# A change to a kernel

A Trainium2 kernel in raw Bass. Each change is traced through the code before it is run; then its result is given, and at the end why.

## The inputs

From the reference program:

~~~python
kernel_name = 'mk_recurrent_d2_jaxref_r8_53f242'
~~~

The reference program's inputs, by name, type and shape:

~~~text
L0_attn_x: float32 [8, 512, 128]
L0_attn_Wq: float32 [2, 128, 128]
L0_attn_Wk: float32 [128, 128]
L0_attn_Wv: float32 [128, 128]
L0_attn_Wo: float32 [128, 256]
L0_ffn_router_w: float32 [8, 128]
L0_ffn_w1_w: float32 [8, 512, 128]
L0_ffn_w1_b: float32 [8, 512]
L0_ffn_w2_w: float32 [8, 128, 512]
L0_ffn_w2_b: float32 [8, 128]
L0_ffn_wg_w: float32 [8, 512, 128]
L0_ffn_wg_b: float32 [8, 512]
L1_attn_conv_w: float32 [128, 7]
L1_attn_norm1_w: float32 [128]
L1_attn_norm2_w: float32 [128]
L1_attn_Wdecay: float32 [128, 128]
L1_attn_bdecay: float32 [128]
L1_attn_Wgate: float32 [128, 128]
L1_attn_bgate: float32 [128]
L1_attn_state_scale: float32 []
L1_attn_Wk: float32 [128, 32]
L1_attn_M: float32 [32, 32]
L1_attn_Wmem: float32 [32, 128]
L1_attn_mem_scale: float32 []
L1_attn_Wc: float32 [384, 128]
L1_attn_bc: float32 [128]
L1_attn_Wup: float32 [128, 512]
L1_attn_Wg: float32 [128, 512]
L1_attn_Wdown: float32 [512, 128]
L1_ffn_weight: float32 [128, 128]
L1_ffn_aux_weight1: float32 [128, 128]
L1_ffn_aux_weight2: float32 [128, 128]
L1_ffn_bias: float32 [128]
~~~

## The kernel

This version passes the check below. Parts that the changes do not touch are left out, as marked.

~~~python
from contextlib import ExitStack
import numpy as np
import concourse.bass as bass
from concourse import mybir
F32 = mybir.dt.float32
BF16 = mybir.dt.bfloat16
U32 = mybir.dt.uint32
I32 = mybir.dt.int32
ALU = mybir.AluOpType
ACT = mybir.ActivationFunctionType
AX = mybir.AxisListType
P = 128
NSEQ, SEQ = 8, 512
TPS = SEQ // P
NT = NSEQ * TPS
E, F = 8, 512
FC = F // P
TAPS = 7
PAD = TAPS - 1
SLOT_TILES = 2 * ((2 * NT + E - 1 + 1) // 2)
SLOTS = SLOT_TILES * P
LN_EPS, RMS_EPS = 1e-5, 1e-6
DECAY_LO, DECAY_HI = 0.05, 0.95
CUM_FLOOR = 1e-7
STEPS = [(3, 0), (0, 0), (3, 1), (0, 1), (2, 0), (1, 0), (2, 1), (1, 1)]
NS = len(STEPS)
ROUTE_AFTER = [[0], [], [], [1], [2], [3], [4], [5]]
NB = NSEQ - 2
LOCAL = 4
CONV_PARTS = LOCAL + 1, LOCAL + 2
COMBINE_AFTER = {2: 0, 3: 1, 6: 2, 7: 3}
C_ID, C_MASK, C_LOW, C_RESET, C_TILE, C_THR, C_EXP = 0, 128, 256, 384, 640, 640 + SLOT_TILES, 672 + SLOT_TILES
C_ALL = C_EXP + E
V_N1, V_N2, V_BDEC, V_BGATE, V_BC, V_BF, V_CONV, V_ALL = 0, 1, 2, 3, 4, 5, 6, 6 + TAPS
def build(nc, t, out):
    ctx = ExitStack()
    with ctx:
        def sb(name, shape, dt=F32):
            return ctx.enter_context(nc.sbuf_tensor(name, shape, dt))
        def sem(name):
            return ctx.enter_context(nc.semaphore(name))
        X = sb("X", [P, NT, P])
        XN = sb("XN", [P, NT, P])
        XNT = sb("XNT", [P, NT * P])
        SA = sb("SA", [P, NT, P])
        WGE = sb("WGE", [P, E, F])
        W1E = sb("W1E", [P, E, F])
        W2E = sb("W2E", [P, E, FC, P])
        BGE = XN[:].rearrange("p (e c) d -> p e (c d)", e=E)
        B1E = sb("B1E", [P, E, F])
        B2E = sb("B2E", [P, E, P])
        CST = sb("CST", [P, C_ALL])
        VEC = sb("VEC", [P, V_ALL])
        WQK = sb("WQK", [P, 3, P])
        ROUT = sb("ROUT", [P, E])
        VO = sb("VO", [P, 3, P])
        CVO = sb("CVO", [P, 2, P])
        YO = [sb(f"YO{u}", [P, P]) for u in range(2)]
        ROPE = sb("ROPE", [P, 4, SEQ])
        W3 = sb("W3", [P, 8, P])
        WMT = sb("WMT", [P, 32])
        MWK = sb("MWK", [32, 32 + P])
        WUP = sb("WUP", [P, F])
        WGT = sb("WGT", [P, F])
        WDN = sb("WDN", [P, FC, P])
        SCL = sb("SCL", [P, 2])
        TAPW = sb("TAPW", [P, TAPS, P])
        WST = sb("WST", [P, P])
        GF = sb("GF", [P, P])
        CHN = sb("CHN", [P, 3, P])
        HB = sb("HB", [P, 2])
        BFC = sb("BFC", [P, 3, P], BF16)
        ONB = sb("ONB", [P, P], BF16)
        HALF = sb("HALF", [P, NT])
        MEAN = sb("MEAN", [P, 1])
        MV = sb("MV", [P, NT, 2])
        VE = sb("VE", [P, NT])
        RSTD = sb("RSTD", [P, NT])
        NMR = sb("NMR", [P, NT])
        GATE = sb("GATE", [P, 2, NT])
        SLOT = sb("SLOT", [P, 2, NT], U32)
        TEXP = sb("TEXP", [P, SLOT_TILES], I32)
        ARENA = 9776
        AR = sb("AR", [P, ARENA])
        class Region:
            def __init__(self, over=AR, size=ARENA):
                self.at, self.over, self.size = 0, over, size
            def take(self, *shape):
                n = int(np.prod(shape))
                v = self.over[:, self.at:self.at + n]
                self.at += n
                assert self.at <= self.size, self.at
                if len(shape) == 2:
                    v = v.rearrange("p (a b) -> p a b", a=shape[0])
                if len(shape) == 3:
                    v = v.rearrange("p (a b c) -> p a b c", a=shape[0], b=shape[1])
                return v
        r = Region(W2E[:].rearrange("p e c d -> p (e c d)"), E * F)
        r1 = Region(W1E[:].rearrange("p e f -> p (e f)"), E * F)
        ST = r.take(NT, 6)
        LG = r.take(NT, E)
        MX = r.take(NT, 8)
        IX = r.take(NT, 8).bitcast(U32)
        IXF = r.take(NT, 2)
        SH = r.take(NT, E)
        SUME = r.take(NT)
        DIF = r.take(NT)
        OH = r.take(2, NT * E)
        MB = r.take(NT * E // 2).bitcast(BF16)
        TOT = r.take(E, NT)
        INC = r.take(E, NT)
        EXC = r.take(E, NT)
        CMP = r.take(E, NT)
        TCN = r.take(E)
        CTL = r.take(E)
        BAS = r.take(E)
        POS = r.take(NT, E)
        PIC = r.take(NT, E)
        SLF = r.take(2, NT)
        CM2 = r1.take(SLOT_TILES, E)
        TEF = r1.take(SLOT_TILES)
        ONES = r1.take(E)
        CNT = r1.take(2, NT * E)
        ZERO = r1.take(9 * P)
        rb = Region()
        XB = rb.take(2, SEQ)
        QT, U = [], []
        for u in range(2):
            if u == 1:
                kept_in_c = rb.at
            QT.append([rb.take(SEQ) for _ in range(3)])
            U.append(rb.take(TPS, 2 * P))
        RT1 = rb.take(SEQ)
        RT2 = rb.take(SEQ)
        PR = [rb.take(SEQ) for _ in range(2)]
        PT = [rb.take(SEQ) for _ in range(2)]
        O0 = [rb.take(P) for _ in range(4)]
        NM = rb.take(NS)
        DEN = rb.take(NS)
        RD = rb.take(NS)
        rc = Region()
        rc.at = kept_in_c
        XG = [rc.take(P) for _ in range(2)]
        XT = [rc.take(P) for _ in range(2)]
        ZB = [rc.take(F) for _ in range(2)]
        TB = [rc.take(F) for _ in range(2)]
        HT = [rc.take(F) for _ in range(2)]
        free = [w[:, e, :] for w in (WGE, B1E) for e in range(E)]
        def take():
            return free.pop(0)
        XNT1 = take()
        DEC = take()
        GTE = take()
        STA = take()
        MIX = take()
        SQR = take()
        H2 = take()
        G1 = take()
        OF = take()
        LOC = take()
        CLP = take()
# ... lines 162 to 168 left out
        UU = W1E[:, 0:FC, :]
        SIL = W1E[:, FC:FC + 2, :]
        HP1 = W2E[:].rearrange("p e c d -> p (e c d)")[:, 0:PAD + SEQ]
        CUM = W2E[:].rearrange("p e c d -> p (e c d)")[:, 2 * SEQ:3 * SEQ + 1]
        Y0 = XN
        Y1 = XNT[:].rearrange("p (n d) -> p n d", d=P)
        B = [ctx.enter_context(nc.psum_tensor(f"bank{i}", [P, 512], F32)) for i in range(8)]
        slots_x = nc.dram_tensor("slots_x", [SLOTS, P], F32, kind="Internal").ap()
        slots_y = nc.dram_tensor("slots_y", [SLOTS, P], F32, kind="Internal").ap()
# ... lines 178 to 244 left out
        d_y1, d_mo, d_g0, d_sg, d_x1, d_mv, d_r, d_xn, d_tr, d_xnt, d_ht = (
            sem(n) for n in ("d_y1", "d_mo", "d_g0", "d_sg", "d_x1", "d_mv", "d_r", "d_xn", "d_tr", "d_xnt", "d_ht"))
        d_dg, d_td, d_tg, d_cum, d_w, d_v, d_sta, d_comb, d_taps, d_mix, d_sq, d_ss, d_sse, d_rs, d_bc, d_h2 = (
            sem(n) for n in ("d_dg", "d_td", "d_tg", "d_cum", "d_w", "d_v", "d_sta", "d_comb", "d_taps", "d_mix",
                             "d_sq", "d_ss", "d_sse", "d_rs", "d_bc", "d_h2"))
        d_f1, d_fg, d_g, d_u, d_sil, d_uu, d_dn, d_s, d_of, d_ot, d_out, d_st = (
# ... lines 251 to 255 left out
        d_loc0 = sem("d_loc0")
        d_loc = sem("d_loc")
        d_dec = sem("d_dec")
        d_pool = sem("d_pool")
# ... lines 260 to 262 left out
        def gate_bank(b):
            return 0 if isinstance(b, int) and b == 0 else 2
# ... lines 265 to 270 left out
        def _(sp):
# ... lines 272 to 276 left out
            for name, dst, count in (("wqk", WQK, ld_attn), ("vo", VO, ld_attn), ("rope", ROPE, ld_attn),
                                     ("vec", VEC, ld_l1), ("w3", W3, ld_l1), ("wmt", WMT, ld_l1)):
                sp.dma_start(dst[:], t[name]).then_inc(count, 16)
            sp.dma_start(MWK[:, 0:32], t["m"]).then_inc(ld_l1, 16)
            sp.dma_start(MWK[:, 32:], t["wkt"]).then_inc(ld_l1, 16)
            sp.dma_start(SCL[:], t["scl"].partition_broadcast(P)).then_inc(ld_l1, 16)
            def stage(b, u):
                sp.dma_start(XB[:, u, :], XNT[:, bass.ds(b * SEQ, SEQ)]).then_inc(xb_ld[u], 16)
# ... lines 285 to 313 left out
            def store_slots(j, u):
                sp.dma_start(slots_y_t[:, bass.ds(j, 1), :], YO[u][:, None, :]).then_inc(c_st[u], 16)
# ... lines 316 to 326 left out
        def _(pool):
# ... lines 328 to 340 left out
            pool.wait_ge(ld_l1, 16 * N_L1)
            pool.tensor_scalar(WST[:], W3[:, 3, :], SCL[:, 0:1], 0.5, ALU.mult, ALU.mult).then_inc(w_ready, 1)
            pool.tensor_scalar(HB[:], VEC[:, V_BDEC:V_BGATE + 1], 0.5, None, ALU.mult).then_inc(w_ready, 1)
            pool.wait_ge(zero_out, 16 * 8)
# ... lines 345 to 360 left out
            pool.wait_ge(c_y, SLOT_TILES)
            def gather(b, lo=0, hi=TPS):
                for n in range(b * TPS + lo, b * TPS + hi):
                    for k, y in ((0, Y0), (1, Y1)):
                        pool.indirect_dma_start(
                            out=y[:, n, :], out_offset=None, in_=slots_y,
                            in_offset=bass.IndirectOffsetOnAxis(ap=SLOT[:, k, n:n + 1], axis=0)).then_inc(d_gat[b], 16)
            own = [0]
            def link(ins):
                own[0] += 1
                ins.then_inc(d_pool, 1)
                pool.wait_ge(d_pool, own[0])
            def front(b):
                tiles = slice(b * TPS, (b + 1) * TPS)
                pool.wait_ge(d_g0, b + 1)
                pool.tensor_tensor(Y0[:, tiles, :], Y0[:, tiles, :], SA[:, tiles, :], ALU.mult).then_inc(d_sg, 1)
            def scales(b):
                pool.wait_ge(d_mv, b + 1)
                link(pool.tensor_scalar(R1, MV1[:, :, 1], LN_EPS, None, ALU.add))
                link(pool.tensor_tensor(R1, R1, HALF[:, 0:TPS], ALU.pow))
                link(pool.tensor_tensor(R2, R1, R1, ALU.mult))
                link(pool.tensor_tensor(R2, R2, MV1[:, :, 1], ALU.mult))
                link(pool.tensor_scalar(R2, R2, RMS_EPS, None, ALU.add))
                link(pool.tensor_tensor(R2, R2, HALF[:, 0:TPS], ALU.pow))
                pool.tensor_tensor(RH, R1, R2, ALU.mult).then_inc(d_r, 1)
            def update(b):
                pool.wait_ge(d_w, b + 1)
                pool.tensor_tensor(GTE, GTE, CLP, ALU.mult).then_inc(d_v, 1)
            def rms(b):
                pool.wait_ge(d_sse, b + 1)
                pool.tensor_tensor(RS, SSE, HALF[:, 0:TPS], ALU.pow).then_inc(d_rs, 1)
            def gathered(b):
                pool.wait_ge(d_gat[b], 16 * 2 * TPS)
                pool.sem_inc(d_got, 1)
# ... lines 395 to 420 left out
        def _(pe):
            pe.wait_ge(ld_const, 16 * N_CONST)
            def router(b):
                pe.wait_ge(a_xnt, b + 1)
                for i in range(TPS):
                    n = b * TPS + i
                    m = n % (NT // 2)
                    mm = pe.matmul(B[6 + 2 * b // NSEQ][:, m * E:(m + 1) * E], XNT[:, n * P:(n + 1) * P], ROUT[:],
                                   start=True, stop=True)
                mm.then_inc(a_lg, 1)
            def transposes(b):
                pe.wait_ge(a_xn, b + 1)
                pe.wait_ge(a_xn2, b + 1)
                if b >= 2:
                    pe.wait_ge(a_xnt, b - 1)
                for i in range(TPS):
                    mm = pe.transpose(B[4 + b % 2][:, i * P:(i + 1) * P], XN[:, b * TPS + i, :], ident)
                mm.then_inc(a_tr, 1)
            def value_output():
                pe.wait_ge(ld_attn, 16 * N_ATTN)
                for h in range(2):
                    mm = pe.matmul(B[2][:, h * P:(h + 1) * P], VO[:, 0, :], VO[:, 1 + h, :], start=True, stop=True)
                mm.then_inc(vo_done, 1)
# ... lines 444 to 458 left out
            def xb_count(b, u):
                return (b - u) * 8 + 16
            def scores(b, u, k):
                i, h = STEPS[k]
                if k == 0:
                    pe.wait_ge(qk_done, 3 * b + 3)
                n = NS * b + k
                if not (isinstance(b, int) and n < 2):
                    pe.wait_ge(exp_done, n - 1)
                bank = B[2 + k % 2]
                pe.matmul(bank[:, 0:(i + 1) * P], QT[u][h][:, i * P:(i + 1) * P], QT[u][2][:, 0:(i + 1) * P],
                          start=True, stop=False)
                pe.matmul(bank[:, i * P:(i + 1) * P], identb, maskb, start=False, stop=True).then_inc(s_full, 1)
            def turn(b, k):
                i, h = STEPS[k]
                n = NS * b + k
                pe.wait_ge(exp_done, n + 1)
                if not (isinstance(b, int) and n < 2):
                    pe.wait_ge(pt_done, n - 1)
                for j in range(i + 1):
                    mm = pe.transpose(B[4 + k % 2][:, j * P:(j + 1) * P], PR[k % 2][:, j * P:(j + 1) * P], ident)
                mm.then_inc(t_done, 1)
# ... lines 481 to 497 left out
            def count():
                pe.wait_ge(r_m, 1)
                pe.wait_ge(one_set, 1)
                pe.wait_ge(prep, 3)
                pe.wait_ge(proj_free, 5)
                pe.matmul(B[0][:, 0:NT * E], lowb, MB, start=True, stop=True)
                pe.matmul(B[0][:, NT * E:2 * NT * E], ONB[:], MB, start=True, stop=True).then_inc(r_cnt, 1)
            def attend(b, u, first=False, last=False):
                for k in range(NS):
                    scores(b, u, k)
# ... lines 508 to 519 left out
            def finish(b):
                turn(b, NS - 1)
                weigh(b, 1, NS - 2)
                weigh(b, 1, NS - 1)
            def composite(step):
                if step == 0:
                    pe.wait_ge(ld_l1, 16 * N_L1)
                    pe.wait_ge(a_xnt, NSEQ)
                    pe.matmul(B[3][0:32, 0:P], WMT[:], W3[:, 4, :], start=True, stop=True).then_inc(w_t1, 1)
                    pe.matmul(B[4][:, 0:P], W3[:, 5, :], W3[:, 6, :], start=True, stop=True).then_inc(w_f1, 1)
                if step == 1:
                    pe.wait_ge(w_c1, 1)
                    pe.matmul(B[3][0:32, P:2 * P], MWK[:, 0:32], CHN[0:32, 0, :], start=True, stop=True
                              ).then_inc(w_t2, 1)
                    pe.wait_ge(w_d1, 1)
                    pe.matmul(B[4][:, P:2 * P], W3[:, 7, :], CHN[:, 2, :], start=True, stop=True).then_inc(w_f2, 1)
                if step == 2:
                    pe.wait_ge(w_c2, 1)
# ... lines 538 to 552 left out
                    project(0, 0, 3)
            pe.wait_ge(w_c3, 1)
            pe.wait_ge(w_gf, 1)
            pe.wait_ge(r_lg, 2)
            attend(0, 0, first=True)
            with pe.Fori(0, NB // 2 - 1) as i:
                attend(i * 2 + 1, 1)
                attend(i * 2 + 2, 0)
            attend(NB - 1, 1)
            finish(NB - 1)
            def c_turn(j, u):
                pe.wait_ge(c_ld[u], (j - u) * 8 + 16)
                if not (isinstance(j, int) and j < 1):
                    pe.wait_ge(c_xt, j)
                pe.transpose(B[0][:, 0:P], XG[u], ident).then_inc(c_tr, 1)
            def c_up(j, u, w, bank, free, full, e, wait):
                if wait:
                    pe.wait_ge(c_xt, j + 1)
                if not (isinstance(j, int) and j < 2):
                    pe.wait_ge(free, j - 1)
                pe.matmul(B[bank + u][:], XT[u], w[:, bass.ds(e, 1), :], start=True, stop=True).then_inc(full, 1)
            def c_hturn(j, u):
                pe.wait_ge(c_hid, j + 1)
                if not (isinstance(j, int) and j < 2):
                    pe.wait_ge(c_ht, j - 1)
                for c in range(FC):
                    mm = pe.transpose(B[5 + u][:, c * P:(c + 1) * P], TB[u][:, c * P:(c + 1) * P], ident)
                mm.then_inc(c_htr, 1)
            def c_down(j, u, e):
                pe.wait_ge(c_ht, j + 1)
                if not (isinstance(j, int) and j < 1):
                    pe.wait_ge(c_yo, j)
                for c in range(FC):
                    mm = pe.matmul(B[7][:, 0:P], HT[u][:, c * P:(c + 1) * P],
                                   W2E[:, bass.ds(e, 1), c, :], start=(c == 0), stop=(c == FC - 1))
                mm.then_inc(c_y, 1)
            e_next, e_this, e_last, e_old = (pe.alloc_register(f"pe_expert_{n}") for n in
                                             ("next", "this", "last", "old"))
            def c_step(j, u, last=False):
                e = pe.snap(e_this, min_val=0, max_val=E - 1)
                e_down = pe.snap(e_old, min_val=0, max_val=E - 1)
                if not last:
                    c_turn(j + 1, 1 - u)
                c_up(j, u, WGE, 1, c_z, c_g, e, True)
                if not last:
                    pe.reg_load(e_next, TEXP[0:1, bass.ds(j + 1, 1)])
                c_up(j, u, W1E, 3, c_t, c_h, e, False)
                if not (isinstance(j, int) and j < 1):
                    c_hturn(j - 1, 1 - u)
                if not (isinstance(j, int) and j < 2):
                    c_down(j - 2, u, e_down)
                pe.reg_mov(e_old, e_last)
                pe.reg_mov(e_last, e_this)
                if not last:
                    pe.reg_mov(e_this, e_next)
            pe.wait_ge(ld_moe, 16 * N_MOE)
            pe.wait_ge(exp_done, NS * NB)
            pe.wait_ge(pt_done, NS * NB)
            pe.wait_ge(o_done, TPS * NB)
            pe.wait_ge(proj_free, 4 * (NB + 1))
            pe.reg_load(e_this, TEXP[0:1, 0:1])
            pe.reg_mov(e_last, e_this)
            pe.reg_mov(e_old, e_this)
            c_turn(0, 0)
            c_step(0, 0)
            c_step(1, 1)
            c_step(2, 0)
            with pe.Fori(1, SLOT_TILES // 2 - 1) as i:
                c_step(i * 2 + 1, 1)
                c_step(i * 2 + 2, 0)
            c_step(SLOT_TILES - 1, 1, last=True)
            c_hturn(SLOT_TILES - 1, 1)
            c_down(SLOT_TILES - 2, 0, pe.snap(e_old, min_val=0, max_val=E - 1))
            c_down(SLOT_TILES - 1, 1, pe.snap(e_last, min_val=0, max_val=E - 1))
            def d_turn(b):
                pe.wait_ge(d_xn, b + 1)
                if not (isinstance(b, int) and b == 0):
                    pe.wait_ge(d_xnt, b)
                    pe.wait_ge(d_ht, b)
                if isinstance(b, int) and b == 0:
                    pe.wait_ge(proj_free, 4 * NSEQ)
                elif isinstance(b, int) and b == 1:
                    pe.wait_ge(d_tg, 1)
                for i in range(TPS):
                    pe.transpose(B[0][:, i * P:(i + 1) * P], XN1[:, i, :], ident)
                for i in range(TPS):
                    mm = pe.transpose(B[1][:, i * P:(i + 1) * P], HS1[:, i, :], ident)
                mm.then_inc(d_tr, 1)
            def d_gates(b):
                pe.wait_ge(d_ht, b + 1)
                bank = gate_bank(b)
                if bank == 0:
                    pe.wait_ge(d_xnt, 1)
                else:
                    pe.wait_ge(d_tg, b)
                    if not (isinstance(b, int) and b == 1):
                        pe.wait_ge(d_sil, FC * (b - 1))
                        pe.wait_ge(d_uu, FC * (b - 1))
                pe.matmul(B[bank][:], W3[:, 0, :], HP1[:, PAD:], start=True, stop=True)
                pe.matmul(B[bank + 1][:], W3[:, 1, :], HP1[:, PAD:], start=True, stop=True).then_inc(d_dg, 1)
            def d_conv(b, lo, hi):
                if lo == LOCAL and not (isinstance(b, int) and b == 0):
                    pe.wait_ge(d_mix, b)
                for j in range(lo, hi):
                    pe.matmul(B[4][:], TAPW[:, j, :], HP1[:, j:j + SEQ], start=(j == LOCAL), stop=False)
                if hi == TAPS:
                    pe.wait_ge(d_loc, (LOCAL - 1) * (b + 1))
                    pe.matmul(B[4][:], W3[:, 2, :], LOC, start=False, stop=False).then_inc(d_taps, 1)
            def d_state(b):
                pe.wait_ge(d_sta, b + 1)
                pe.matmul(B[4][:], WST[:], STA, start=False, stop=True).then_inc(d_comb, 1)
            def d_ffn1(b):
                pe.wait_ge(d_xnt, b + 1)
                if not (isinstance(b, int) and b == 0):
                    pe.wait_ge(d_uu, FC * b)
                pe.matmul(B[6][:], GF[:], XNT1, start=True, stop=True).then_inc(d_f1, 1)
            def d_squares(b):
                pe.wait_ge(d_sq, b + 1)
                if not (isinstance(b, int) and b == 0):
                    pe.wait_ge(d_s, b)
                for i in range(TPS):
                    mm = pe.matmul(B[7][:, i:i + 1], SQR[:, i * P:(i + 1) * P], MEAN[:], start=True, stop=True)
                mm.then_inc(d_ss, 1)
            def d_roots(b):
                pe.wait_ge(d_rs, b + 1)
                for i in range(TPS):
                    mm = pe.matmul(B[7][:, i * P:(i + 1) * P], RS[:, i:i + 1].broadcast_to([P, P]), ident,
                                   start=True, stop=True)
                mm.then_inc(d_bc, 1)
            def d_up(b, c, last=False):
                n = FC * b + c
                if c == 0:
                    pe.wait_ge(d_h2, b + 1)
                    if not (isinstance(b, int) and b == 0):
                        pe.wait_ge(d_out, b)
                elif c == 1:
                    if not last:
                        pe.wait_ge(d_tg, b + 2)
                else:
                    pe.wait_ge(d_sil, n - 1)
                pe.matmul(B[5 - 3 * (c % 2)][:], WGT[:, c * P:(c + 1) * P], H2, start=True, stop=True
                          ).then_inc(d_g, 1)
                if c == 0:
                    pe.wait_ge(d_act, b + 1)
                elif c > 1:
                    pe.wait_ge(d_uu, n - 1)
                pe.matmul(B[6 - 3 * (c % 2)][:], WUP[:, c * P:(c + 1) * P], H2, start=True, stop=True
                          ).then_inc(d_u, 1)
            def d_down(b, c):
                pe.wait_ge(d_uu, FC * b + (c + 1))
                mm = pe.matmul(B[7][:], WDN[:, c, :], UU[:, c, :], start=(c == 0), stop=(c == FC - 1))
                if c == FC - 1:
                    mm.then_inc(d_dn, 1)
            def d_back(b):
                pe.wait_ge(d_of, b + 1)
                pe.wait_ge(d_sil, FC * b + FC)
                for i in range(TPS):
                    mm = pe.transpose(B[5][:, i * P:(i + 1) * P], OF[:, i * P:(i + 1) * P], ident)
                mm.then_inc(d_ot, 1)
            def d_step(b, first=False, last=False):
                d_conv(b, CONV_PARTS[1], TAPS)
                d_state(b)
                if not last:
                    d_turn(b + 1)
                if not first:
                    d_back(b - 1)
                d_squares(b)
                if not last:
                    d_gates(b + 1)
                    d_conv(b + 1, LOCAL, CONV_PARTS[0])
                d_roots(b)
                d_ffn1(b)
                if not last:
                    d_conv(b + 1, *CONV_PARTS)
                d_up(b, 0)
                d_up(b, 1, last)
                d_down(b, 0)
                d_up(b, 2)
                d_down(b, 1)
                d_up(b, 3)
                d_down(b, 2)
                d_down(b, 3)
            pe.wait_ge(c_yo, SLOT_TILES)
            pe.wait_ge(c_ht, SLOT_TILES)
            pe.wait_ge(ld_up, 16 * N_UP)
            pe.wait_ge(w_ready, 3)
            pe.wait_ge(prep, 3)
            attend(NB, 0, first=True)
            attend(NB + 1, 1, last=True)
            finish(NB + 1)
            pe.wait_ge(exp_done, NS * NSEQ)
            pe.wait_ge(pt_done, NS * NSEQ)
            pe.wait_ge(o_done, TPS * NSEQ)
            d_conv(0, LOCAL, CONV_PARTS[1])
            d_step(0, first=True)
            with pe.Fori(1, NSEQ - 1) as b:
                d_step(b)
            d_step(NSEQ - 1, last=True)
            d_back(NSEQ - 1)
        @block.vector
        def _(dve):
            own = [0]
            def link(ins):
                own[0] += 1
                ins.then_inc(dve_own, 1)
                dve.wait_ge(dve_own, own[0])
            def stats(b):
                dve.wait_ge(ld_x[b], 16)
                for n in range(b * TPS, (b + 1) * TPS):
                    s = dve.bn_stats(ST[:, n, :], X[:, n, :])
                link(s)
                for n in range(b * TPS, (b + 1) * TPS):
                    s = dve.bn_aggr(MV[:, n, :], ST[:, n, :])
                s.then_inc(a_mv, 1)
            def normalise(b):
                dve.wait_ge(a_rstd, 2 * b + 1)
                for n in range(b * TPS, b * TPS + 2):
                    s = dve.tensor_scalar(XN[:, n, :], X[:, n, :], MV[:, n, 0:1], RSTD[:, n:n + 1], ALU.subtract,
                                          ALU.mult)
                s.then_inc(a_xn, 1)
            stats(0)
            for b in range(NSEQ):
                if b + 1 < NSEQ:
                    stats(b + 1)
                dve.wait_ge(a_mv, b + 1)
                normalise(b)
            dve.wait_ge(ld_const, 16 * N_CONST)
            dve.tensor_copy(BFC[:].rearrange("p a b -> p (a b)"), CST[:, 0:3 * P]).then_inc(prep, 1)
            def by_expert(v):
                return v.rearrange("p (n e) -> p n e", e=E)
            def top_two(half):
                dve.wait_ge(a_lg, NSEQ // 2 * (half + 1))
                tiles = slice(half * NT // 2, (half + 1) * NT // 2)
                dve.tensor_copy(LG[:, tiles, :], by_expert(B[6 + half][:, 0:NT // 2 * E])).then_inc(r_lg, 1)
                dve.wait_ge(r_lg, half + 1)
                for n in range(NT)[tiles]:
                    s = dve.max(MX[:, n, :], LG[:, n, :])
                link(s)
                for n in range(NT)[tiles]:
                    s = dve.max_index(IX[:, n, :], MX[:, n, :], LG[:, n, :])
                link(s)
            def route(part):
                if part == 0:
                    dve.tensor_tensor(SH, LG, MX[:, :, 0:1].broadcast_to([P, NT, E]), ALU.subtract)
                    dve.tensor_tensor(DIF, MX[:, :, 1], MX[:, :, 0], ALU.subtract).then_inc(r_sh, 1)
                    link(dve.tensor_copy(IXF, IX[:, :, 0:2]))
                    iexp = CST[:, None, C_EXP:C_EXP + E].broadcast_to([P, NT, E])
                    for k in range(2):
                        s = dve.tensor_tensor(by_expert(OH[:, k, :]), iexp,
                                              IXF[:, :, k:k + 1].broadcast_to([P, NT, E]), ALU.is_equal)
                    link(s)
                    dve.tensor_tensor(MB, OH[:, 0, :], OH[:, 1, :], ALU.add).then_inc(r_m, 1)
                if part == 1:
                    dve.wait_ge(r_exp, 1)
                    link(dve.tensor_reduce(SUME, SH, AX.X, ALU.add))
                    link(dve.reciprocal(GATE[:, 0, :], SUME))
                    dve.tensor_tensor(GATE[:, 1, :], DIF, GATE[:, 0, :], ALU.mult)
                if part == 2:
                    dve.wait_ge(r_cnt_out, 1)
                    link(dve.tensor_copy(TOT, CNT[:, 1, :].rearrange("p (n e) -> p e n", e=E)))
                    link(dve.tensor_tensor_scan(INC.rearrange("p e n -> p (e n)"), CST[:, C_RESET:C_RESET + NT * E],
                                                TOT.rearrange("p e n -> p (e n)"), 0.0, ALU.mult, ALU.add))
                    link(dve.tensor_tensor(EXC, INC, TOT, ALU.subtract))
                if part == 3:
                    link(dve.tensor_tensor(CMP, INC[:, :, NT - 1:NT].broadcast_to([P, E, NT]),
                                           CST[:, None, C_THR:C_THR + NT].broadcast_to([P, E, NT]), ALU.is_gt))
                    link(dve.tensor_reduce(TCN, CMP, AX.X, ALU.add))
                    dve.wait_ge(prep, 3)
                    link(dve.tensor_tensor_scan(CTL, ONES, TCN, 0.0, ALU.mult, ALU.add))
                    link(dve.tensor_tensor(BAS, CTL, TCN, ALU.subtract))
                    link(dve.tensor_scalar(BAS, BAS, float(P), None, ALU.mult))
                if part == 4:
                    link(dve.tensor_tensor(POS, by_expert(CNT[:, 0, :]), EXC.rearrange("p e n -> p n e"), ALU.add))
                    link(dve.tensor_tensor(POS, POS, BAS[:, None, :].broadcast_to([P, NT, E]), ALU.add))
                    for k in range(2):
                        link(dve.tensor_tensor(PIC, POS, by_expert(OH[:, k, :]), ALU.mult))
                        link(dve.tensor_reduce(SLF[:, k, :], PIC, AX.X, ALU.add))
# ... lines 830 to 850 left out
            def combine(b, c):
                k = {0: 2, 1: 3, 2: 6, 3: 7}[c]
                i, _ = STEPS[k]
                dve.wait_ge(pv_done, NS * b + (k + 1))
                dve.wait_ge(rd_done, NS * b + (k + 1))
                dve.wait_ge(o0_done, TPS * b + (c + 1))
                reg = B[6 + k % 2][:, 0:P]
                dve.scalar_tensor_tensor(out=SA[:, bass.ds(b * TPS + i, 1), :].rearrange("p a d -> p (a d)"), in0=reg,
                                         scalar=RD[:, k:k + 1], in1=O0[c], op0=ALU.mult, op1=ALU.add
                                         ).then_inc(o_done, 1)
            def row_max(b, k):
                i, _ = STEPS[k]
                dve.wait_ge(s_full, NS * b + (k + 1))
                dve.tensor_reduce(NM[:, k:k + 1], B[2 + k % 2][:, 0:(i + 1) * P], AX.X, ALU.max,
                                  negate=True).then_inc(max_done, 1)
            def denominator(b, k):
                dve.wait_ge(exp_done, NS * b + (k + 1))
                dve.reciprocal(RD[:, k:k + 1], DEN[:, k:k + 1]).then_inc(rd_done, 1)
            def attend(b, u, first=False, last=False):
                for k in range(NS):
                    row_max(b, k)
# ... lines 872 to 898 left out
            def finish(b):
                denominator(b, NS - 1)
                combine(b, 2)
                combine(b, 3)
# ... lines 903 to 915 left out
            def c_out(j, u, e):
                dve.wait_ge(c_y, j + 1)
                if not (isinstance(j, int) and j < 2):
                    dve.wait_ge(c_st[u], (j - u) * 8)
                dve.tensor_tensor(YO[u][:, None, :], B[7][:, None, 0:P], B2E[:, bass.ds(e, 1), :], ALU.add
                                  ).then_inc(c_yo, 1)
            e_next, e_this, e_last, e_old, e_oldest = (dve.alloc_register(f"dve_expert_{n}") for n in
                                                       ("next", "this", "last", "old", "oldest"))
            def c_step(j, u, last=False):
                first = isinstance(j, int) and j < 2
                e = dve.snap(e_this, min_val=0, max_val=E - 1)
# ... lines 927 to 968 left out
            def tiles(b):
                return bass.ds(b * TPS, TPS)
            def d_front1(b):
                dve.wait_ge(d_y1, b + 1)
                dve.wait_ge(d_got, b + 1)
                for i in range(TPS):
                    n = b * TPS + i
                    y = Y0[:, bass.ds(n, 1), :].rearrange("p a d -> p (a d)")
                    s = dve.scalar_tensor_tensor(out=y, in0=y, scalar=GATE[:, 0, bass.ds(n, 1)],
                                                 in1=Y1[:, bass.ds(n, 1), :].rearrange("p a d -> p (a d)"),
                                                 op0=ALU.mult, op1=ALU.add)
                s.then_inc(d_mo, 1)
            def d_early_gate(b):
                dve.wait_ge(d_th, b + 1)
                y = Y0[:, tiles(b), :]
                dve.scalar_tensor_tensor(out=y, in0=SIL[:, b, :].rearrange("p (i d) -> p i d", d=P), scalar=1.0, in1=y,
                                         op0=ALU.add, op1=ALU.mult).then_inc(d_g0, 1)
            def d_front2(b):
                dve.wait_ge(d_sg, b + 1)
                early = isinstance(b, int) and b < 2
                dve.scalar_tensor_tensor(out=X[:, tiles(b), :], in0=Y0[:, tiles(b), :], scalar=0.5 if early else 1.0,
                                         in1=X[:, tiles(b), :], op0=ALU.mult, op1=ALU.add).then_inc(d_x1, 1)
                dve.wait_ge(d_zero, 3)
                dve.wait_ge(d_x1, b + 1)
                for i in range(TPS):
                    s = dve.bn_stats(ST1[:, i, :], X[:, bass.ds(b * TPS + i, 1), :].rearrange("p a d -> p (a d)"))
                s.then_inc(d_own, 1)
                dve.wait_ge(d_zero, 3)
                if not (isinstance(b, int) and b == 0):
                    dve.wait_ge(d_r, b)
                dve.wait_ge(d_own, b + 1)
                for i in range(TPS):
                    s = dve.bn_aggr(MV1[:, i, :], ST1[:, i, :])
                s.then_inc(d_mv, 1)
            def d_front3(b):
                dve.wait_ge(d_mv, b + 1)
                dve.wait_ge(d_r, b + 1)
                if not (isinstance(b, int) and b == 0):
                    dve.wait_ge(d_tr, b)
                for i in range(TPS):
                    x = X[:, bass.ds(b * TPS + i, 1), :].rearrange("p a d -> p (a d)")
                    dve.tensor_scalar(XN1[:, i, :], x, MV1[:, i, 0:1], R1[:, i:i + 1], ALU.subtract, ALU.mult)
                    s = dve.tensor_scalar(HS1[:, i, :], x, MV1[:, i, 0:1], RH[:, i:i + 1], ALU.subtract, ALU.mult)
                s.then_inc(d_xn, 1)
            def d_decay(b):
                dve.wait_ge(d_td, b + 1)
                dve.tensor_scalar(DEC, DEC, 2 * DECAY_LO - 1, 2 * DECAY_HI - 1, ALU.max, ALU.min).then_inc(d_dec, 1)
                dve.wait_ge(d_dec, 2 * b + 1)
                dve.tensor_scalar(DEC, DEC, 0.5, 0.5, ALU.mult, ALU.add).then_inc(d_dec, 1)
            def d_cumulate(b):
                dve.wait_ge(d_dec, 2 * b + 2)
                dve.tensor_tensor_scan(CUM[:, 1:], DEC, ZERO1, 1.0, ALU.mult, ALU.add).then_inc(d_cum, 1)
            def d_update(b):
                dve.wait_ge(d_tg, b + 1)
                dve.scalar_tensor_tensor(out=GTE, in0=GTE, scalar=1.0, in1=HP1[:, PAD:], op0=ALU.add, op1=ALU.mult)
                dve.wait_ge(d_cum, b + 1)
                dve.tensor_scalar(CLP, CUM[:, 0:SEQ], 1.0 / CUM_FLOOR, 1.0, ALU.mult, ALU.min).then_inc(d_w, 1)
            def d_scan(b):
                dve.wait_ge(d_v, b + 1)
                if not (isinstance(b, int) and b == 0):
                    dve.wait_ge(d_comb, b)
                dve.tensor_tensor_scan(STA, GTE, DEC, 0.0, ALU.add, ALU.mult).then_inc(d_sta, 1)
            def d_mixed(b):
                dve.wait_ge(d_comb, b + 1)
                dve.scalar_tensor_tensor(out=MIX, in0=B[4][:], scalar=VEC[:, V_BC:V_BC + 1], in1=XNT1, op0=ALU.add,
                                         op1=ALU.add).then_inc(d_mix, 1)
            def d_meansq(b):
                dve.wait_ge(d_ss, b + 1)
                if not (isinstance(b, int) and b == 0):
                    dve.wait_ge(d_rs, b)
                dve.tensor_scalar(SSE, B[7][:, 0:TPS], RMS_EPS, None, ALU.add).then_inc(d_sse, 1)
            def d_local(b, j):
                dve.wait_ge(d_loc0, b + 1)
                if not (isinstance(b, int) and b == 0 and j == 1):
                    dve.wait_ge(d_loc, (LOCAL - 1) * b + (j - 1))
                dve.scalar_tensor_tensor(out=LOC, in0=HP1[:, j:j + SEQ], scalar=VEC[:, V_CONV + j:V_CONV + j + 1],
                                         in1=LOC, op0=ALU.mult, op1=ALU.add).then_inc(d_loc, 1)
            def d_h2_of(b):
                dve.wait_ge(d_bc, b + 1)
                dve.wait_ge(d_mix, b + 1)
                dve.scalar_tensor_tensor(out=H2, in0=B[7][:], scalar=VEC[:, V_N2:V_N2 + 1], in1=MIX, op0=ALU.mult,
                                         op1=ALU.mult).then_inc(d_h2, 1)
            def d_gated(b, c):
                n = FC * b + c
                dve.wait_ge(d_u, n + 1)
                dve.wait_ge(d_sil, n + 1)
                dve.tensor_tensor(UU[:, c, :], B[6 - 3 * (c % 2)][:], SIL[:, c % 2, :], ALU.mult).then_inc(d_uu, 1)
            def d_sum(b):
                dve.wait_ge(d_dn, b + 1)
                if not (isinstance(b, int) and b == 0):
                    dve.wait_ge(d_ot, b)
                dve.tensor_tensor(OF, B[7][:], MIX, ALU.add).then_inc(d_s, 1)
                dve.wait_ge(d_s, b + 1)
                dve.wait_ge(d_fg, b + 1)
                dve.tensor_tensor(OF, OF, G1, ALU.mult).then_inc(d_of, 1)
            def d_add(b):
                dve.wait_ge(d_ot, b + 1)
                dve.tensor_tensor(X[:, tiles(b), :], X[:, tiles(b), :], B[5][:].rearrange("p (i d) -> p i d", d=P),
                                  ALU.add).then_inc(d_out, 1)
            def d_step(b, first=False, front=True, last=False):
                d_mixed(b)
                if not first:
                    d_add(b - 1)
                d_meansq(b)
                if not last:
                    d_local(b + 1, 1)
                    d_local(b + 1, 2)
                    d_decay(b + 1)
                d_h2_of(b)
                if front:
                    d_front1(b + 2)
                if not last:
                    d_cumulate(b + 1)
                    d_update(b + 1)
                d_gated(b, 0)
                d_gated(b, 1)
                if front:
                    d_front2(b + 2)
                if not last:
                    d_local(b + 1, 3)
                    d_scan(b + 1)
                d_gated(b, 2)
                d_gated(b, 3)
                if front:
                    d_front3(b + 2)
                d_sum(b)
            dve.wait_ge(c_hid, SLOT_TILES)
            dve.wait_ge(c_htr, SLOT_TILES)
            dve.wait_ge(c_y, SLOT_TILES)
            attend(NB, 0, first=True)
            attend(NB + 1, 1, last=True)
            finish(NB + 1)
            d_decay(0)
            d_cumulate(0)
            d_update(0)
            for j in range(1, LOCAL):
                d_local(0, j)
            d_scan(0)
            d_front3(1)
            d_step(0, first=True)
            with dve.Fori(1, NSEQ - 2) as b:
                d_step(b)
            d_step(NSEQ - 2, front=False)
            d_step(NSEQ - 1, front=False, last=True)
            d_add(NSEQ - 1)
        @block.scalar
        def _(act):
            act.wait_ge(one_set, 1)
            act.activation(MEAN[:], ONB[:, 0:1], ACT.Copy, scale=1.0 / P).then_inc(prep, 1)
            def normalise(b):
                act.wait_ge(ld_x[b], 16)
                act.wait_ge(a_rstd, 2 * b + 2)
                for n in range(b * TPS + 2, (b + 1) * TPS):
                    s = act.activation(XN[:, n, :], X[:, n, :], ACT.Identity, bias=NMR[:, n:n + 1],
                                       scale=RSTD[:, n:n + 1])
                s.then_inc(a_xn2, 1)
            def transposed(b):
                act.wait_ge(a_tr, b + 1)
                act.activation(XNT[:, b * SEQ:(b + 1) * SEQ], B[4 + b % 2][:], ACT.Copy).then_inc(a_xnt, 1)
            for b in range(NSEQ):
                normalise(b)
                if b >= 1:
                    transposed(b - 1)
            transposed(NSEQ - 1)
            act.wait_ge(ld_l1, 16 * N_L1)
            act.wait_ge(w_t1, 1)
            act.activation(CHN[0:32, 0, :], B[3][0:32, 0:P], ACT.Copy).then_inc(w_c1, 1)
            act.wait_ge(w_f1, 1)
            act.activation(CHN[:, 2, :], B[4][:, 0:P], ACT.Copy).then_inc(w_d1, 1)
            act.wait_ge(w_t2, 1)
            act.activation(CHN[0:32, 1, :], B[3][0:32, P:2 * P], ACT.Copy).then_inc(w_c2, 1)
            act.wait_ge(w_f2, 1)
            act.activation(GF[:], B[4][:, P:2 * P], ACT.Copy).then_inc(w_gf, 1)
            act.wait_ge(w_t3, 1)
            act.activation(CHN[:, 0, :], B[3][:, 2 * P:3 * P], ACT.Copy, scale=SCL[:, 1:2]).then_inc(w_c3, 1)
            def exponent(b, k):
                i, _ = STEPS[k]
                n = NS * b + k
                act.wait_ge(max_done, n + 1)
                if not (isinstance(b, int) and n < 2):
                    act.wait_ge(t_done, n - 1)
                act.activation(PR[k % 2][:, 0:(i + 1) * P], B[2 + k % 2][:, 0:(i + 1) * P], ACT.Exp,
                               bias=NM[:, k:k + 1], accum_out=DEN[:, k:k + 1]).then_inc(exp_done, 1)
            def turned(b, k):
                i, _ = STEPS[k]
                n = NS * b + k
                act.wait_ge(t_done, n + 1)
                if not (isinstance(b, int) and n < 2):
                    act.wait_ge(pv_done, n - 1)
                act.activation(PT[k % 2][:, 0:(i + 1) * P], B[4 + k % 2][:, 0:(i + 1) * P], ACT.Copy
                               ).then_inc(pt_done, 1)
            def head0(b, c):
                k = {0: 0, 1: 1, 2: 4, 3: 5}[c]
                n = NS * b + k
                act.wait_ge(pv_done, n + 1)
                act.wait_ge(rd_done, n + 1)
                reg = B[6 + k % 2][:, 0:P]
                act.activation(O0[c], reg, ACT.Copy, scale=RD[:, k:k + 1]).then_inc(o0_done, 1)
            def values(b, u):
                act.wait_ge(proj_full, 4 * b + 4)
                act.activation(U[u][:, 0:2, :], B[0][:].rearrange("p (i d) -> p i d", i=2), ACT.Copy)
                act.activation(U[u][:, 2:4, :], B[1][:].rearrange("p (i d) -> p i d", i=2), ACT.Copy
                               ).then_inc(proj_free, 1)
            def attend(b, u, first=False, last=False):
                for k in range(NS):
                    if k in (3, 4):
                        head0(b, k - 3)
                    if k == 7:
                        head0(b, 2)
                    if k == 0 and not first:
                        head0(b - 1, 3)
                    exponent(b, k)
                    if not (first and k == 0):
                        turned(b if k else b - 1, (k - 1) % NS)
                    if isinstance(b, int) and b == 0:
                        if k == 1:
                            act.wait_ge(r_sh, 1)
                            act.activation(SH, SH, ACT.Exp)
                            act.activation(DIF, DIF, ACT.Exp).then_inc(r_exp, 1)
                        if k == 2:
                            act.wait_ge(r_cnt, 1)
                            act.activation(CNT.rearrange("p a b -> p (a b)"), B[0][:], ACT.Copy).then_inc(r_cnt_out, 1)
                    if isinstance(b, int) and b == NB:
                        if k == 5:
                            d_front1(0)
# ... lines 1194 to 1207 left out
            def finish(b):
                turned(b, NS - 1)
                if b == NSEQ - 1:
                    d_gates(0)
                head0(b, 3)
            values(0, 0)
            for j in range(TAPS):
                s = act.activation(TAPW[:, j, :], W3[:, 2, :], ACT.Copy, scale=VEC[:, V_CONV + j:V_CONV + j + 1])
            s.then_inc(w_am, 1)
            attend(0, 0, first=True)
# ... lines 1218 to 1222 left out
            def c_xturned(j, u):
                act.wait_ge(c_tr, j + 1)
                if not (isinstance(j, int) and j < 2):
                    act.wait_ge(c_h, j - 1)
                act.activation(XT[u], B[0][:, 0:P], ACT.Copy).then_inc(c_xt, 1)
            def c_hturned(j, u):
                act.wait_ge(c_htr, j + 1)
                if not (isinstance(j, int) and j < 2):
                    act.wait_ge(c_y, j - 1)
                act.activation(HT[u], B[5 + u][:], ACT.Copy).then_inc(c_ht, 1)
            def c_gelu_of(j, u):
                act.wait_ge(c_z, j + 1)
                act.activation(ZB[u], ZB[u], ACT.Gelu).then_inc(c_gelu, 1)
            def load_slots(j, u):
                act.dma_start(XG[u][:, None, :], slots_x_t[:, bass.ds(j, 1), :]).then_inc(c_ld[u], 16)
            def c_step(j, u, first=False, last=False, load=True):
                if not last:
                    c_xturned(j + 1, 1 - u)
                    if load:
                        load_slots(j + 3, 1 - u)
                c_gelu_of(j, u)
                if not first:
                    c_hturned(j - 1, 1 - u)
# ... lines 1246 to 1255 left out
            with act.Fori(1, SLOT_TILES // 2 - 2) as i:
                c_step(i * 2 + 1, 1)
                c_step(i * 2 + 2, 0)
            c_step(SLOT_TILES - 3, 1, load=False)
            c_step(SLOT_TILES - 2, 0, load=False)
            c_step(SLOT_TILES - 1, 1, last=True)
            c_hturned(SLOT_TILES - 1, 1)
            def d_front1(b):
                act.wait_ge(d_got, b + 1)
                for i in range(TPS):
                    n = b * TPS + i
                    y = Y1[:, bass.ds(n, 1), :].rearrange("p a d -> p (a d)")
                    s = act.activation(y, y, ACT.Copy, scale=GATE[:, 1, bass.ds(n, 1)])
                s.then_inc(d_y1, 1)
            def d_front2(b):
                act.wait_ge(d_mo, b + 1)
                y = Y0[:, bass.ds(b * TPS, TPS), :]
                act.activation(y, y, ACT.Silu).then_inc(d_g0, 1)
            def d_tanh(b):
                act.wait_ge(d_mo, b + 1)
                act.activation(SIL[:, b, :], Y0[:, b * TPS:(b + 1) * TPS, :].rearrange("p i d -> p (i d)"), ACT.Tanh,
                               scale=0.5).then_inc(d_th, 1)
            def d_turned(b):
                act.wait_ge(d_tr, b + 1)
                if not (isinstance(b, int) and b == 0):
                    act.wait_ge(d_taps, b)
                    act.wait_ge(d_dg, b)
                    act.wait_ge(d_w, b)
                act.activation(HP1[:, PAD:], B[1][:], ACT.Copy, scale=VEC[:, V_N1:V_N1 + 1]).then_inc(d_ht, 1)
            def d_local0(b):
                act.wait_ge(d_ht, b + 1)
                if not (isinstance(b, int) and b == 0):
                    act.wait_ge(d_taps, b)
                act.activation(LOC, HP1[:, 0:SEQ], ACT.Copy, scale=VEC[:, V_CONV:V_CONV + 1]).then_inc(d_loc0, 1)
            def d_xturned(b):
                act.wait_ge(d_tr, b + 1)
                if not (isinstance(b, int) and b == 0):
                    act.wait_ge(d_f1, b)
                    act.wait_ge(d_mix, b)
                act.activation(XNT1, B[0][:], ACT.Copy).then_inc(d_xnt, 1)
            def d_gates(b):
                act.wait_ge(d_dg, b + 1)
                if not (isinstance(b, int) and b == 0):
                    act.wait_ge(d_sta, b)
                bank = gate_bank(b)
                act.activation(DEC, B[bank][:], ACT.Tanh, bias=HB[:, 0:1], scale=0.5).then_inc(d_td, 1)
                act.activation(GTE, B[bank + 1][:], ACT.Tanh, bias=HB[:, 1:2], scale=0.5).then_inc(d_tg, 1)
            def d_square(b):
                act.wait_ge(d_mix, b + 1)
                if not (isinstance(b, int) and b == 0):
                    act.wait_ge(d_ss, b)
                act.activation(SQR, MIX, ACT.Square).then_inc(d_sq, 1)
            def d_gate1(b):
                act.wait_ge(d_f1, b + 1)
                if not (isinstance(b, int) and b == 0):
                    act.wait_ge(d_of, b)
                act.activation(G1, B[6][:], ACT.Tanh, bias=VEC[:, V_BF:V_BF + 1]).then_inc(d_act, 1)
            def d_gate1_silu(b):
                act.wait_ge(d_act, b + 1)
                act.activation(G1, G1, ACT.Silu).then_inc(d_fg, 1)
            def d_silu(b, c):
                n = FC * b + c
                act.wait_ge(d_g, n + 1)
                if not (isinstance(n, int) and n < 2):
                    act.wait_ge(d_uu, n - 1)
                act.activation(SIL[:, c % 2, :], B[5 - 3 * (c % 2)][:], ACT.Silu).then_inc(d_sil, 1)
            def d_step(b, front=True, last=False):
                d_square(b)
                if not last:
                    d_turned(b + 1)
                if not last:
                    d_local0(b + 1)
                    d_gates(b + 1)
                if front:
                    d_front1(b + 2)
                d_gate1(b)
                if not last:
                    d_xturned(b + 1)
                d_silu(b, 0)
                if front:
                    d_front2(b + 2)
                d_silu(b, 1)
                d_gate1_silu(b)
                d_silu(b, 2)
                d_silu(b, 3)
# ... lines 1341 to 1349 left out
            with act.Fori(1, NSEQ - 2) as b:
                d_step(b)
            d_step(NSEQ - 2, front=False)
            d_step(NSEQ - 1, front=False, last=True)
_PAIRS_APART = np.concatenate([np.arange(0, P, 2), np.arange(1, P, 2)])
def _rope_tables():
    theta = (np.float32(10000.0) ** (np.float32(-2.0) * np.arange(0, P, 2, dtype=np.float32) / np.float32(P)))
    ang = np.arange(SEQ, dtype=np.float32)[None, :] * np.tile(theta.astype(np.float32), 2)[:, None]
    sign = np.where(np.arange(P) < P // 2, 1.0, -1.0).astype(np.float32)[:, None]
    cos, sin = np.cos(ang), np.sin(ang) * sign
    scale = np.float32(P ** -0.5)
    return np.ascontiguousarray(np.stack([cos, sin, cos * scale, sin * scale], axis=1).astype(np.float32))
def _constants():
    c = np.zeros((P, C_ALL), np.float32)
    r = np.arange(P)
    c[:, C_ID:C_ID + P] = np.eye(P)
    c[:, C_MASK:C_MASK + P] = np.where(r[None, :] > r[:, None], -1e30, 0.0)
    c[:, C_LOW:C_LOW + P] = r[:, None] < r[None, :]
    c[:, C_RESET:C_RESET + NT * E] = np.arange(NT * E) % NT != 0
    c[:, C_TILE:C_TILE + SLOT_TILES] = np.arange(SLOT_TILES)
    c[:, C_THR:C_THR + NT] = P * np.arange(NT)
    c[:, C_EXP:C_EXP + E] = np.arange(E)
    return c
def kernel(**inputs):
# ... lines 1374 to 1376 left out
    def cont(x):
        return np.ascontiguousarray(x)
# ... lines 1379 to 1407 left out
    }
    nc = bacc.Bacc("TRN2", target_bir_lowering=False, num_devices=1)
    t = {k: nc.dram_tensor(f"in_{k}", v.shape, mybir.dt.from_np(v.dtype), kind="ExternalInput").ap()
         for k, v in arrays.items()}
    out = nc.dram_tensor("out", (NSEQ * SEQ, P), F32, kind="ExternalOutput").ap()
# ... lines 1413 to 1416 left out
~~~

## The check

Each version is built for the chip and then run in the instruction-level simulator with its race detector on. The run must end, and the outputs must be finite and agree with the reference within bounds. A version can fail by a data race, a semaphore race, a deadlock, NaN or inf, wrong values, a read of memory that it has not written, or a refusal by the build. The simulator fills memory that was never written with NaN and refuses most reads of bytes that still belong to an earlier tile.

## Change 1, to the kernel above

~~~diff
--- before.py
+++ after.py
@@ -26,7 +26,7 @@
 NS = len(STEPS)
 ROUTE_AFTER = [[0], [], [], [1], [2], [3], [4], [5]]
 NB = NSEQ - 2
-LOCAL = 4
+LOCAL = 5
 CONV_PARTS = LOCAL + 1, LOCAL + 2
 COMBINE_AFTER = {2: 0, 3: 1, 6: 2, 7: 3}
 C_ID, C_MASK, C_LOW, C_RESET, C_TILE, C_THR, C_EXP = 0, 128, 256, 384, 640, 640 + SLOT_TILES, 672 + SLOT_TILES
@@ -716,12 +716,12 @@
                     d_turn(b + 1)
                 if not first:
                     d_back(b - 1)
+                d_ffn1(b)
                 d_squares(b)
                 if not last:
                     d_gates(b + 1)
                     d_conv(b + 1, LOCAL, CONV_PARTS[0])
                 d_roots(b)
-                d_ffn1(b)
                 if not last:
                     d_conv(b + 1, *CONV_PARTS)
                 d_up(b, 0)
@@ -1085,7 +1085,8 @@
                 if front:
                     d_front2(b + 2)
                 if not last:
-                    d_local(b + 1, 3)
+                    for j in range(3, LOCAL):
+                        d_local(b + 1, j)
                     d_scan(b + 1)
                 d_gated(b, 2)
                 d_gated(b, 3)
~~~

### Trace

1. The diff, hunk by hunk.
- `LOCAL` goes 4 to 5. `CONV_PARTS = LOCAL + 1, LOCAL + 2` becomes (6, 7). `(LOCAL - 1)` in the `d_loc` counts goes 3 to 4. The set-up loop `for j in range(1, LOCAL)` gains j = 4, and the `start=(j == LOCAL)` tap moves to 5. Touched: `LOC`, `HP1`, `TAPW`, B[4], `d_loc`, `d_taps`.
- PE `d_step`: `d_ffn1(b)` moves ahead of `d_squares(b)` (B[6], `GF`, `XNT1`, `d_f1`).
- DVE `d_step`: `d_local(b + 1, 3)` becomes a loop over j = 3, 4, still after `d_gated(b, 1)`.

2. Indices. `d_local(b, 4)` reads `HP1[:, 4:516]`, inside 518 columns, and the scalar is `VEC` column 6+4 = 10 of 13. `TAPW` is filled for all seven taps. The operands have the same form as for j = 3, so nothing is illegal here.

3. The `d_loc` arithmetic. Set-up for b = 0 runs j = 1..4, giving 4. For b = 1, `dve.wait_ge(d_loc, (LOCAL - 1) * b + (j - 1))` is 4, 5, 6, 7 for j = 1..4, and the total for batch 1 is 8. The numbering is consistent on the DVE side.

4. The calls of `d_conv` on PE. With LOCAL = 4 the three slices were [4,5), [5,6), [6,7), and only the last has `hi == TAPS`. Now they are [5,6), [6,7), [7,7).
- Before the loop, `d_conv(0, LOCAL, CONV_PARTS[1])` is (0, 5, 7): taps 5 and 6, then the tail `if hi == TAPS`, which waits `d_loc >= 4`, adds `W3[:, 2, :]` times `LOC`, and increments `d_taps` to 1.
- `d_step(0)` opens with `d_conv(0, 7, 7)`. The tap loop is empty, yet `hi == TAPS` holds again: a second `LOC` matmul into B[4] with `start=False`, and `d_taps` reaches 2.

So the local part is accumulated twice: a value fault, if the run reaches an output.

5. Does the early `d_taps` open a race on `LOC` or `HP1` at once? ACT `d_turned(1)` waits `d_taps >= 1` but also `d_tr >= 2`. That comes from `d_turn(1)`, issued on PE after the second `LOC` matmul. The Trainium skill states that matmuls start and complete in program order, so `d_tr` = 2 implies the second read is finished. `d_local0(1)` follows `d_ht >= 2`, later still. Ordered for batch 1.

6. The moved `d_ffn1(0)`: it waits `d_xnt >= 1`, which `d_turn(1)` on PE has already required. For B[6], PE has waited `o_done` for every batch. Its reader `d_gate1(0)` waits `d_f1`, and `d_up(0, 0)` writes B[6] only after `d_act >= 1`. For b >= 1 it also waits `d_uu >= 4b`, met by the previous step's `d_gated(b-1, 3)`. The move is harmless.

7. Where does the new tail wait sit within `d_step(0)`? PE order: `d_roots(0)`, then `d_conv(1, 6, 7)`, then `d_up(0, 0)`. `d_conv(1, 6, 7)` now has `hi == TAPS`, so it executes `pe.wait_ge(d_loc, (LOCAL - 1) * (b + 1))` with b = 1: `d_loc >= 8`. In the former order this wait came in the next `d_step`, after all of step 0's `d_up`.

8. Can DVE bring `d_loc` to 8 before `d_up(0, 0)`? DVE `d_step(0)`: `d_mixed`, `d_meansq`, `d_local(1, 1)` (5), `d_local(1, 2)` (6), `d_decay(1)`, `d_h2_of(0)`, `d_front1(2)`, `d_cumulate(1)`, `d_update(1)`, then `d_gated(0, 0)`. That one waits `d_u >= n + 1` = 1. The only increment of `d_u` shown is in `d_up`, which PE has not reached. `d_local(1, 3)` and `d_local(1, 4)`, the increments 7 and 8, lie behind it on the same DVE stream.

9. Any way out? ACT reaches `d_silu(0, 0)`, which waits `d_g >= 1`, also from `d_up(0, 0)`. Pool's printed functions never increment `d_loc`. The cycle is closed: PE waits for `d_loc` 8 at value 6, and DVE waits for `d_u` 1 at value 0. It holds on every schedule, since each side is one in-order stream.

10. Weighing. The double `LOC` term (step 4) would spoil the values, but outputs of this phase are not complete when step 0 stops. The left-out lines of the ACT set-up and Pool loop cannot supply the missing increments that DVE owns. The forecast is a hang in the first `d_step`, ahead of the wrong sums.

Verdict before the run: it deadlocks (chance of passing: 2 in 100).

### Result

The version deadlocked.

~~~text
DeadlockException: Deadlock detected!
simulate(): machine quiescent with 53 timeline(s) still parked — deadlock:
  core 0 I-2139: parked on SemWait { wait: SyncWait { sync_type: semaphore, id: 231, ant_name: Some("d_loc"), wait_mode: sem_ge_imm, wait_value: Some(8), wait_reg: None }, receive_overhead_ns: 29 }
  core 0 I-3566: parked on SemWait { wait: SyncWait { sync_type: semaphore, id: 218, ant_name: Some("d_u"), wait_mode: sem_ge_imm, wait_value: Some(1), wait_reg: None }, receive_overhead_ns: 11 }
  core 0 I-4568: parked on SemWait { wait: SyncWait { sync_type: semaphore, id: 217, ant_name: Some("d_g"), wait_mode: sem_ge_imm, wait_value: Some(1), wait_reg: None }, receive_overhead_ns: 8 }
[cut]
~~~

## Trying a fix

Steps 4, 7 and 8 found it: the message parks PE on `d_loc` 8, DVE on `d_u` 1 and ACT on `d_g` 1; its rest is cut. `hi == TAPS` must stop selecting two slices; only the one starting at `CONV_PARTS[1]` may run the tail.

~~~diff
--- before.py
+++ after.py
@@ -656,5 +656,5 @@
                 for j in range(lo, hi):
                     pe.matmul(B[4][:], TAPW[:, j, :], HP1[:, j:j + SEQ], start=(j == LOCAL), stop=False)
-                if hi == TAPS:
+                if lo == CONV_PARTS[1]:
                     pe.wait_ge(d_loc, (LOCAL - 1) * (b + 1))
                     pe.matmul(B[4][:], W3[:, 2, :], LOC, start=False, stop=False).then_inc(d_taps, 1)
~~~

Only the call opening `d_step` has `lo` = 7, so the tail runs once per batch and `d_taps` rises by one. Its wait for `4 * (b + 1)` now follows the previous step's `d_up` calls, which let DVE reach j = 3 and 4. Taps 5 and 6 still precede the tail on PE, covering `HP1` reuse. The early `d_ffn1` keeps its bank waits. The remaining risk is likely only a use of `LOCAL` in left-out lines. Chance of passing: 93 in 100.

The patched version passed the check.

The patch cures the fault: it passed the check with `LOCAL = 5`, all `d_local` taps and the earlier `d_ffn1` kept, and no order was added. The run did not test the `d_ffn1` hunk alone, and the patched version was not run on a chip. "selecting two slices" holds for each batch; over the code three calls met `hi == TAPS`, the set-up's `d_conv(0, 5, 7)` among them. The forecast's remark on left-out lines was a guess.

## Why change 1 failed

The deciding rule comes from the code: a wait placed, in one engine's in-order stream, ahead of the work that its missing increments depend on cannot be met. With `LOCAL = 4` the middle slice was (5, 6), which failed `hi == TAPS`, so the wait came only in the next `d_step`.

A chip would hang too, since the Trainium skill's page on debugging hangs names unsatisfiable semaphore waits as a cause (not run).

The trace in hindsight. The forecast was right, and steps 7 to 9 decided it.

Step 10 dismisses left-out ACT and Pool lines unseen; the parked `d_loc` wait settles that nothing there supplied the increments in time.

Step 4's second fault, the `LOC` term added twice and `d_taps` reaching 2 in batch 0, was hidden by the hang, so no run shows it alone. The patched version lacks it: the pre-loop `d_conv` has `lo` = 5 and runs taps only, and the call that opens each `d_step` adds `LOC` once. It keeps the moved `d_ffn1`, as step 6 allowed.

To carry over. When a constant that cuts a loop into slices changes, recompute every slice and see which call now meets an end condition such as `hi == TAPS`; then check that the wait under it still stands after the work of its own engine that leads to its increments.
